# A change to a kernel

A Trainium2 kernel in raw Bass. Each change is traced through the code before it is run; then its result is given, and at the end why.

## The inputs

The reference program's inputs, by name, type and shape:

~~~text
x: float32 [3125, 64]
src: int32 [53125]
dst: int32 [53125]
edge_attr_32: float32 [53125, 32]
edge_type_3: int32 [53125]
edge_weight: float32 [53125]
L0_gnn_eps: float32 [3]
L0_gnn_W1: float32 [3, 64, 64]
L0_gnn_b1: float32 [3, 64]
L0_gnn_g1: float32 [3, 64]
L0_gnn_be1: float32 [3, 64]
L0_gnn_W2: float32 [3, 64, 64]
L0_gnn_b2: float32 [3, 64]
L0_gnn_g2: float32 [3, 64]
L0_gnn_be2: float32 [3, 64]
L0_gnn_bn_g: float32 [3, 64]
L0_gnn_bn_be: float32 [3, 64]
L1_gnn_W1: float32 [96, 128]
L1_gnn_b1: float32 [128]
L1_gnn_W2: float32 [128, 64]
L1_gnn_b2: float32 [64]
L1_gnn_W3: float32 [128, 128]
L1_gnn_b3: float32 [128]
L1_gnn_W4: float32 [128, 64]
L1_gnn_b4: float32 [64]
L2_gnn_Wl: float32 [64, 64]
L2_gnn_bl: float32 [64]
L2_gnn_Wa: float32 [32, 1]
L2_gnn_ba: float32 [1]
L2_gnn_Wd: float32 [64, 64]
L2_gnn_bd: float32 [64]
L2_gnn_Wf: float32 [192, 1]
L2_gnn_bf: float32 [1]
L3_gnn_weight: float32 [3, 64, 64]
L3_gnn_gamma: float32 [64]
L3_gnn_beta: float32 [64]
~~~

## The kernel

This version passes the check below. Parts that the changes do not touch are left out, as marked.

~~~python
import math
from contextlib import ExitStack, contextmanager
import concourse.bass as bass
from concourse import mybir
from concourse.alu_op_type import AluOpType as ALU
F32 = mybir.dt.float32
I32 = mybir.dt.int32
BF16 = mybir.dt.bfloat16
F16 = mybir.dt.float16
U16 = mybir.dt.uint16
ACT = mybir.ActivationFunctionType
AX = mybir.AxisListType.X
N = 3125
C = 64
E_EDGES = 53125
FE = 32
HID = 128
HEADS, HD = 4, 16
RELS = 3
TILE = 128
WIN = 32
NP_, NT = 125, 25
# ... lines 23 to 26 left out
BODY = 2 * HALF
T_GIVEN = -(-E_EDGES // (TILE * BODY)) * BODY
BLOCKS = -(-N // WIN)
T_SORTED = -(-(T_GIVEN + BLOCKS) // BODY) * BODY
CH = 4
NCH = -(-NT // CH)
ROW2 = C + 2 * HEADS + 2
FAR = 1 << 20
BIG = 1.0e30
# ... lines 36 to 42 stand in the diff
SLOTS = 128
SB = NT + 1
BLOCK_ROWS = SLOTS * SB
# ... lines 46 to 51 stand in the diff
P_B1, P_G1, P_BE1, P_B2, P_G2, P_BE2, P_BNG, P_BNB, P_EPS = range(0, 27, 3)
P_L1B3, P_BL, P_BD, P_GAMMA, P_BETA, P_BA, P_BF = range(27, 34)
P_WF, P_A1, P_A2, P_COLS = 34, 37, 41, 45
def cols(c):
    return slice(c * CH * NP_, min((c + 1) * CH, NT) * NP_)
def tiles(c):
    return range(c * CH, min((c + 1) * CH, NT))
class Chain:
    def __init__(self, eng, sem):
        self.eng, self.sem, self.n, self.i = eng, sem, 0, None
    def __call__(self, ins):
        ins.then_inc(self.sem, 1)
        self.n += 1
        if self.i is None:
            self.eng.wait_ge(self.sem, self.n)
        else:
            self.eng.wait_ge(self.sem, self.i * self.per + self.n)
    @contextmanager
    def loop(self, rounds, per):
        before = self.n
        with self.eng.Fori(0, rounds) as i:
            self.i, self.per = i, per
            yield i
            assert self.n == before + per, (self.n - before, per)
        self.i, self.n = None, before + per * rounds
class Carver:
    def __init__(self, whole, at=0):
        self.whole, self.at = whole, at
# ... lines 80 to 102 left out
def build(nc, I, out):
# ... lines 104 to 107 left out
    ids_out = dram("ids_out", [NT, 3, SB * SLOTS], F16)
    e1_out = dram("e1_out", [NT, SLOTS, SB * HID])
    deg_out = dram("deg_out", [2, NT, NP_])
    hot_out = dram("hot_out", [NT, SLOTS, SB * 128], BF16)
# ... lines 112 to 122 left out
    with ExitStack() as ctx:
        def sb(name, shape, dt=F32):
            return ctx.enter_context(nc.sbuf_tensor(name, shape, dt))
# ... lines 126 to 133 stand in the diff
        ones = sb("ones", [128, 128])
        zeros = sb("zeros", [128, BANK], BF16)
        prm = sb("prm", [128, P_COLS])
# ... lines 137 to 164 left out
        wz = sb("wz", [128, 4 * HID])
# ... lines 166 to 168 left out
        flag_f = sb("flag_f", [1, 2])
        flag = sb("flag", [1, 1], I32)
# ... lines 171 to 175 left out
        slot_row = keep([128, T_GIVEN], I32)
        rec_at = keep.at
        rec_in = keep([128, T_GIVEN, REC])
        rest_at = keep.at
        rk = Carver(arena, rec_at + 2 * QUARTER * REC)
        src_r, dst_r, dst_n, dst_w = (rk([128, T_GIVEN], I32) for _ in range(4))
        tile_no = rk([128, T_GIVEN], I32)
# ... lines 183 to 190 stand in the diff
        sh = Carver(arena, rest_at)
        recd = [sh([128, SB * REC]) for _ in range(2)]
        idt = [sh([128, 3, SB]) for _ in range(2)]
        idrow = [sh([3 * SB, SLOTS], F16) for _ in range(2)]
# ... lines 195 to 198 left out
        adj = [sh([128, NT, SLOTS], BF16) for _ in range(2)]
# ... lines 200 to 207 left out
        adj_in = [ring([128, NT, SLOTS], BF16) for _ in range(NA)]
# ... lines 209 to 335 left out
        vt = agg[0:HEADS, :]
        diag = work
# ... lines 338 to 344 stand in the diff
        def sem(name):
            if name in sems:
                return sems[name]
            if name not in branch_sems:
                if len(branch_sems) == len(by_branch):
                    by_branch.append(ctx.enter_context(nc.semaphore(f"branch{len(by_branch)}")))
                branch_sems[name] = by_branch[len(branch_sems)]
            return branch_sems[name]
# ... lines 353 to 363 left out
        V, A, M = nc.vector, nc.scalar.activation, nc.tensor.matmul
# ... lines 365 to 368 left out
        def norm_row(k, l, n):
            return tabn[:, 0:1, (3 * k + l) * C:(3 * k + l + 1) * C].to_broadcast([NP_, n, C])
        def half_tiles(i, h):
            return bass.ds(i * BODY + h * HALF, HALF)
# ... lines 373 to 379 stand in the diff
                     (xn[:, :, :], I["x"].rearrange("(i p) c -> p i c", p=NP_)),
                     (wgin[:, 0:3, :], I["L0_gnn_W1"].rearrange("l a b -> a l b")),
                     (wgin[:, 3:6, :], I["L0_gnn_W2"].rearrange("l a b -> a l b")),
                     (w1a, I["L1_gnn_W1"][0:C, :]), (w1b[0:FE, :], I["L1_gnn_W1"][C:C + FE, :]),
                     (w1b[FE:FE + 1, :], I["b1_row"]),
                     (w2[:, :], I["L1_gnn_W2"]), (w3a[:, :], I["L1_gnn_W3"][0:C, :]),
                     (w3b[:, :], I["L1_gnn_W3"][C:2 * C, :]), (w4[:, :], I["L1_gnn_W4"]),
                     (wl[:, :], I["L2_gnn_Wl"]), (wd[:, :], I["L2_gnn_Wd"]),
                     (wrel[:, :, :], I["L3_gnn_weight"].rearrange("r a b -> a r b")),
                     (brow[:, :], I["brow"])]
            loads += [(wz[FE * k:FE * k + FE, HID * k:HID * k + HID], I["L1_gnn_W1"][C:C + FE, :]) for k in range(4)]
            assert len(loads) == N_LOADS
            for to, of in loads:
                sp.dma_start(to, of).then_inc(sem("params"), 16)
        def block_rows(d):
            return recs[d * BLOCK_ROWS:(d + 1) * BLOCK_ROWS, :].rearrange("(p j) f -> p (j f)", j=SB)
        def sp_quarter(sp, q):
            sp.dma_start(rec_in[:, q * QUARTER:(q + 1) * QUARTER, :],
# ... lines 398 to 405 stand in the diff
            g.iota(iota_i[:, :], pattern=[[1, 128]], base=0, channel_multiplier=0).then_inc(sem("consts"), 1)
            g.iota(pidx_i[:, 0:1], pattern=[[0, 1]], base=0, channel_multiplier=1).then_inc(sem("consts"), 1)
            g.iota(tile_no, pattern=[[1, T_GIVEN]], base=0, channel_multiplier=0).then_inc(sem("consts"), 1)
# ... lines 409 to 415 stand in the diff
            d = dst_tm[0:E.ch, 0:E.nc, :]
            near = work[0:E.ch, 0, 0:E.nc, :]
            V.scalar_tensor_tensor(out=near, in0=d, scalar=float(FAR), in1=d, op0=ALU.is_lt,
                                   op1=ALU.mult).then_inc(sem("dve"), 1)
            chain.n += 1
            chain(V.tensor_reduce(base_f[0:E.ch, 0:E.nc], d, AX, ALU.min))
            chain(V.tensor_reduce(span[0:E.ch, 0:E.nc], near, AX, ALU.max))
            chain(V.tensor_tensor(span[0:E.ch, 0:E.nc], span[0:E.ch, 0:E.nc], base_f[0:E.ch, 0:E.nc],
                                  ALU.subtract))
            chain(V.tensor_scalar(base_f[0:E.ch, 0:E.nc], base_f[0:E.ch, 0:E.nc], float(N - 1), None,
                                  ALU.min))
            V.tensor_reduce(span[0:E.ch, 7:8], span[0:E.ch, 0:E.nc], AX, ALU.max)\
                .then_inc(sem("dve"), 1)
            chain.n += 1
        def dve_start(dve, chain):
            dve.wait_ge(sem("consts"), N_CONSTS)
            V.tensor_copy(iota_f[:, :], iota_i[:, :]).then_inc(sem("dve"), 1)
# ... lines 433 to 442 stand in the diff
            V.tensor_scalar(lower16, iota_f[:, :], pidx_f[:, 0:1], None, ALU.is_gt)
            chain(V.tensor_scalar(trash, pidx_f[:, 0:1], float(NT * BLOCK_ROWS), None, ALU.add))
            dve_rank(dve, chain)
        def dve_folds(dve, chain):
            dve.wait_ge(sem("params"), 16 * N_LOADS)
# ... lines 448 to 456 left out
            chain(V.tensor_tensor(fpq[:, 1:2], prm[0:C, P_WF + 1:P_WF + 2], prm[0:C, P_WF + 2:P_WF + 3],
                                  ALU.subtract))
            for k, of in ((0, fold[:, 2:5, :].rearrange("p a b -> p (a b)")), (9, prm[0:C, P_BNB:P_BNB + 3])):
                n = of.shape[1]
                chain(V.tensor_tensor(tabn[0:C, 1, k * C:(k + n) * C].rearrange("p (a b) -> p a b", b=C),
                                      ident[0:C, 0:C].unsqueeze(1).to_broadcast([C, n, C]),
                                      of.unsqueeze(2).to_broadcast([C, n, C]), ALU.mult))
# ... lines 464 to 468 left out
        def dve_rank(dve, chain):
            dve.wait_ge(sem("rank_in"), 64)
            for to, of in ((src_blk, src_r), (dst_blk, dst_r)):
                V.tensor_scalar(to, of, -float(NP_ // 2), 1.0 / NP_, ALU.add, ALU.mult).then_inc(sem("dve"), 1)
                chain.n += 1
            for step in (MAGIC, -MAGIC):
                dve.wait_ge(sem("dve"), chain.n)
                for to in (src_blk, dst_blk):
                    V.tensor_scalar(to, to, step, None, ALU.add).then_inc(sem("dve"), 1)
                    chain.n += 1
            dve.wait_ge(sem("dve"), chain.n)
            V.tensor_copy(src_h, src_blk).then_inc(sem("dve"), 1)
# ... lines 481 to 495 stand in the diff
            chain(V.tensor_tensor(test, dst_r, dst_w, ALU.is_ge))
            chain(V.tensor_reduce(broken[:, 1:2], test, AX, ALU.max))
            chain(V.scalar_tensor_tensor(out=test, in0=dst_blk, scalar=16.6, in1=tile_no, op0=ALU.mult,
                                         op1=ALU.subtract))
# ... lines 500 to 547 stand in the diff
                sp.dma_start(to, of).then_inc(sem("edges_in"), 16)
        def dve_edges(dve, chain, E):
            ch = E.ch
            b = base_f[0:ch, 0:E.nc]
            chain(V.tensor_scalar(bank_from[0:ch, 0:NB - 1], iota_f[0:ch, 1:NB], float(STEP), None, ALU.mult))
# ... lines 553 to 555 left out
            chain(V.tensor_tensor(cmp, b.unsqueeze(2).to_broadcast([ch, E.nc, NB - 1]),
                                  bank_from[0:ch, 0:NB - 1].unsqueeze(1).to_broadcast([ch, E.nc, NB - 1]), ALU.is_ge))
            chain(V.tensor_reduce(off_f[0:ch, 0:E.nc], cmp, AX, ALU.add))
            chain(V.scalar_tensor_tensor(out=off_f[0:ch, 0:E.nc], in0=off_f[0:ch, 0:E.nc], scalar=float(WIN),
                                         in1=b, op0=ALU.mult, op1=ALU.add))
            for c in range(E.nc):
                V.tensor_scalar(diag[0:ch, 0, c, 0:ch], ident[0:ch, 0:ch], base_f[0:ch, c:c + 1], None,
                                ALU.mult)
                V.tensor_scalar(diag[0:ch, 1, c, 0:ch], ident[0:ch, 0:ch], off_f[0:ch, c:c + 1], None,
# ... lines 565 to 583 left out
        def pe_edges(pe, E):
            for c in range(E.nc):
                pe.wait_ge(sem("diag_ready"), c + 1)
                M(bank(c, E.ch), ones[0:E.ch, :], diag[0:E.ch, 0, c, 0:E.ch], start=True, stop=True)
                M(bank(c, E.ch, 256)[0:1, :], ones[0:E.ch, 0:1], diag[0:E.ch, 1, c, 0:E.ch],
                  start=True, stop=True, skip_group_check=True).then_inc(sem("base_out"), 1)
        def pool_gather(pool, E, s, table, width):
            with pool.Fori(0, E.rounds) as i:
                for h in range(2):
                    pool.wait_ge(sem(f"staged{h}"), E.staged(s, i))
                    pool.sem_inc(sem("gather_started"), 1)
                    for k in range(HALF):
                        nc.gpsimd.indirect_dma_start(
                            out=rows[:, h, k, 0:width], out_offset=None, in_=table,
                            in_offset=bass.IndirectOffsetOnAxis(ap=stage[:, h, k:k + 1], axis=0))\
# ... lines 599 to 625 left out
        def dve_norm(dve, chain, q, after=None, base=None):
            base = 2 * q if base is None else base
            for part, (a, b) in enumerate(PARTS):
                if after is not None:
                    dve.wait_ge(*after(part))
# ... lines 631 to 640 left out
                dve.wait_ge(sem("ln_sd"), base + part + 1)
# ... lines 642 to 672 left out
        def ln3_root(act, part):
            a, b = PARTS3[part]
            act.wait_ge(sem("ln_var"), LN3 + part + 1)
            A(stat[:, 2, a:b], stat[:, 1, a:b], ACT.Sqrt).then_inc(sem("ln_sd"), 1)
        def ln3_end(dve, chain, part):
            a, b = PARTS3[part]
            dve.wait_ge(sem("ln_sd"), LN3 + part + 1)
# ... lines 680 to 694 left out
        def act_norm(act, q, base=None):
            base = 2 * q if base is None else base
            for part, (a, b) in enumerate(PARTS):
                act.wait_ge(sem("ln_var"), base + part + 1)
# ... lines 699 to 710 left out
        def pool_gin(pool, E):
            pool.wait_ge(sem("consts"), N_CONSTS)
# ... lines 713 to 778 left out
        def act_gin(act, E):
            act.wait_ge(sem("consts"), N_CONSTS)
# ... lines 781 to 887 left out
        def pe_edge(pe, E):
# ... lines 889 to 912 left out
            with pe.Fori(0, E.rounds) as i:
                for h in range(2):
                    at = pe_windows(pe, i, h)
                    pe.wait_ge(sem(f"attr_in{h}"), i * 16 + 16)
                    def project(p):
                        pe.wait_ge(sem("px_added"), i * 4 + (2 * h + p + 1))
                        for k in range(4 * p, 4 * p + 4):
                            ins = M(bank(7, HID, (k % 4) * HID),
                                    attr[:, h, k * TILE:(k + 1) * TILE], w1b[:, :], start=True, stop=True,
                                    skip_group_check=True)
# ... lines 923 to 954 left out
        def dve_edge(dve, chain, E):
# ... lines 956 to 987 left out
            dve_norm(dve, chain, 1, lambda part: (sem("m_ev"), (4, NCH)[part]))
        def act_edge(act, E):
# ... lines 990 to 1004 left out
            with act.Fori(0, E.rounds) as i:
                for h in range(2):
                    for p in range(2):
                        act.wait_ge(sem("px_added"), i * 4 + (2 * h + p + 2))
                        four = work[:, h, 4 * p:4 * p + 4, :]
                        A(four, four, ACT.Relu).then_inc(sem("relued"), 1)
# ... lines 1011 to 1032 left out
        def pe_made_weights(pe):
# ... lines 1034 to 1037 left out
            M(bank(7, 1, 256)[0:C, :], brow[:, 0:C], ones[0:1, 0:1], start=True, stop=True,
              skip_group_check=True).then_inc(sem("weights_made"), 1)
# ... lines 1040 to 1050 left out
            M(bank(6, C, 2 * HID)[0:NP_, :], ones[0:1, 0:NP_], brow[:, C:2 * C], start=True, stop=True,
              skip_group_check=True).then_inc(sem("weights_made"), 1)
# ... lines 1053 to 1112 left out
        def sp_att_tables(sp, E):
# ... lines 1114 to 1118 left out
            sp.dma_start(va_tab[N:N + WIN, :], I["nought"][:, 0:2 * HEADS]).then_inc(sem("va_tail"), 16)
# ... lines 1120 to 1122 left out
        def act_signs(act, chain, E):
            with chain.loop(E.rounds, 2) as i:
                for h in range(2):
                    act.wait_ge(sem(f"l_ready{h}"), i + 1)
                    A(msk[:, h], onehot[:, half_tiles(i, h), :], ACT.Copy, bias=-BIG, scale=BIG)\
                        .then_inc(sem("mask"), 1)
# ... lines 1129 to 1169 left out
        def dve_signs(dve, chain, E):
# ... lines 1171 to 1180 left out
            with chain.loop(E.rounds, 2 * HALF + 2) as i:
                for h in range(2):
# ... lines 1183 to 1199 left out
                    dve.wait_ge(sem("mask"), i * 2 + (h + 1))
                    wide = [TILE, HALF // 2, HEADS, WIN]
                    for p, done in enumerate(("l_half", f"l_ready{h}")):
                        four = slice(4 * p, 4 * p + 4)
# ... lines 1204 to 1210 left out
                    V.tensor_reduce(mxg[:, h, :], ps[:, 4 * BANK:6 * BANK].rearrange("p (a b) -> p a b", b=TILE),
                                    AX, ALU.max).then_inc(sem("l_max"), 1)
# ... lines 1213 to 1282 left out
        def pool_va(pool, E):
# ... lines 1284 to 1286 left out
            for c in range(E.nc):
                nc.gpsimd.indirect_dma_start(
                    out=winv[0:E.ch, c, :], out_offset=None, in_=va_tab,
                    in_offset=bass.IndirectOffsetOnAxis(ap=base_i[0:E.ch, c:c + 1], axis=0))\
# ... lines 1291 to 1505 left out
        def dve_rel(dve, chain, E):
# ... lines 1507 to 1538 left out
            dve_norm(dve, chain, 3, lambda part: (sem("y_ev"), (4, NCH)[part]))
# ... lines 1540 to 1551 left out
        def sp_out(sp, base=6):
            for part, (a, b) in enumerate(PARTS):
                sp.wait_ge(sem("xn_ready"), base + part + 1)
# ... lines 1555 to 1570 left out
        at_blk, first, held, before, full = (rest[:, 840 + k:841 + k] for k in range(5))
# ... lines 1572 to 1634 left out
        def act_sort(act):
            act.wait_ge(sem("consts"), N_CONSTS)
# ... lines 1637 to 1655 left out
                act.wait_ge(sem("attr_stored"), i * 16 + 16)
                A(attr_s, ps[0:FE, BANK:3 * BANK], ACT.Copy).then_inc(sem("attr_back"), 1)
            act.wait_ge(sem("attr_back"), T_SORTED // HALF + 1)
# ... lines 1659 to 1666 stand in the diff
                sp.dma_start(to, I[of]).then_inc(sem("edges_in"), 16)
            sp.wait_ge(sem("empty_ready"), 1)
# ... lines 1669 to 1671 left out
            with sp.Fori(0, T_GIVEN // HALF) as i:
                sp.wait_ge(sem("rec_free"), i + 1)
                sp.dma_start(rec[:, :, 4:RECORD], I["attr_r"][bass.ds(i * (HALF * TILE), HALF * TILE), :]
                             .rearrange("(k p) f -> p k f", p=TILE)).then_inc(sem("rec_attr"), 16)
            sp.wait_ge(sem("rec_free"), T_GIVEN // HALF + 1)
# ... lines 1677 to 1688 left out
        def pool_sort(pool):
            g = nc.gpsimd
            pool.wait_ge(sem("fb_start"), 1)
            g.memset(src_i[:, T_GIVEN:TM + BODY], 0).then_inc(sem("fb_consts"), 1)
            g.memset(rel_i[:, T_GIVEN:TM + BODY], 0).then_inc(sem("fb_consts"), 1)
            g.memset(rows[:, :, :, C:C + 1], 1.0).then_inc(sem("fb_consts"), 1)
            pool.wait_ge(sem("emptied"), 16 * (T_SORTED // HALF + 1))
            with pool.Fori(0, T_GIVEN // HALF) as i:
# ... lines 1697 to 1699 left out
                for k in range(HALF):
                    nc.gpsimd.indirect_dma_start(
                        out=records, out_offset=bass.IndirectOffsetOnAxis(ap=place_st[:, k:k + 1], axis=0),
                        in_=rec[:, k, :], in_offset=None).then_inc(sem("scattered_rec"), 16)
                pool.wait_ge(sem("scattered_rec"), i * (16 * HALF) + 16 * HALF)
                pool.sem_inc(sem("rec_free"), 1)
        def fits(eng):
            eng.wait_ge(sem("flag"), 1)
# ... lines 1708 to 1724 left out
        def act_passes(act, E):
# ... lines 1726 to 1728 left out
            act_signs(act, Chain(act, sem("act")), E)
# ... lines 1730 to 1750 left out
        def last_tile(d):
            return min((83 * d + 103) // 5, T_GIVEN - 1)
        def last_chunk(d):
            return last_tile(d) // CHUNK
        def groups(d):
# ... lines 1756 to 1772 stand in the diff
        DEGREES = 36
        STEPS = 26 * 2 + NT + 6
# ... lines 1775 to 1780 left out
        def tail_at(l, g, part):
            for i in range(NCH):
                c = NCH - 1 - i if l == 2 else i
                p = NT - 1 - tiles(c)[0] if l == 2 else tiles(c)[-1]
                if at_step(l, p) + (1 if l == 0 else 2) + part == g:
# ... lines 1786 to 1792 stand in the diff
            sp.wait_ge(sem("weights_made"), 7)
            for to, of in ((w3_rows[C:C + 1, :], b23[:, :]), (watt[C + 1:C + 2, :], batt[:, :]),
                           (xt_rows[C + 1:C + 2, :], ones[0:NT, 0:NP_]), (w1a_rows[C + 1:C + 2, :], I["b1_row"])):
                sp.dma_start(to, of).then_inc(sem("rows_in"), 16)
            ahead = 0
# ... lines 1798 to 1805 stand in the diff
                    sp.dma_start(recd[d % 2], block_rows(d)).then_inc(sem(f"block_in{d % 2}"), 16)
                    filed = (last_chunk(d) + 1) * CHUNK * REC
                    while ahead < NA and ahead + 2 <= d and (ahead + 1) * NT * SLOTS // 2 <= filed:
# ... lines 1809 to 1811 left out
                if step >= 1:
# ... lines 1813 to 1820 left out
                    sp.dma_start(ids_out[d].rearrange("k (j e) -> (k j) e", e=SLOTS), idrow[d % 2])\
# ... lines 1822 to 1854 left out
        def dve_shadow(dve, chain):
# ... lines 1856 to 1862 left out
            for step in range(STEPS):
# ... lines 1864 to 1885 left out
                if 1 <= step <= NT:
# ... lines 1887 to 1890 left out
                    ends = idrow[d % 2][0:SB, :]
# ... lines 1892 to 1912 left out
        def pe_shadow(pe):
            for c in range(NCH):
                pe_y(pe, -1, c, c)
            for step in range(STEPS):
                if step < NT:
# ... lines 1918 to 1929 left out
                    for g in range(7):
# ... lines 1931 to 1934 left out
                        for k, j in enumerate(sb_tiles(g)):
                            to = bank(4 + n % 2, SLOTS, k * SLOTS)
                            ins = M(to, hot_s[d % 2][:, j, :], hot_d[d % 2][:, j, :], start=True, stop=j != d,
                                    skip_group_check=True)
                            if j == d:
                                ins = M(to, hot_s[d % 2][:, NT, :], hot_d[d % 2][:, NT, :], start=False, stop=True,
                                        skip_group_check=True)
# ... lines 1942 to 1992 left out
        def act_shadow(act):
# ... lines 1994 to 1996 left out
            for step in range(STEPS):
                if step < NT:
# ... lines 1999 to 2008 left out
                    A(idrow[d % 2], bank(0, SLOTS)[0:3 * SB, :], ACT.Copy).then_inc(sem("ids_turned"), 1)
# ... lines 2010 to 2100 left out
        def pe_y(pe, l, i, c):
            if l < 0:
                if c == 0:
                    pe.wait_ge(sem("params"), 16 * N_LOADS)
# ... lines 2105 to 2129 left out
        def dve_low(dve, l, i, c):
            n = (l + 1) * NCH + i
            dve.wait_ge(sem("y_mid"), n + 1)
            V.tensor_tensor(y_parts(l, c)[:, :, 2 * C:3 * C], y_rest[:, 0:chunk(c), :], y_parts(l, c)[:, :, C:2 * C],
                            ALU.subtract).then_inc(sem("y_low"), 1)
# ... lines 2135 to 2202 left out
        def pe_degrees(pe):
            pe.wait_ge(sem("deg_made"), 1)
            nc.tensor.transpose(bank(5, NP_)[0:2 * NT, :], deg[:, 2:4, :].rearrange("p k i -> p (k i)"),
                                ident[0:NP_, 0:NP_]).then_inc(sem("deg_turned"), 1)
# ... lines 2207 to 2256 left out
        def pe_edge2(pe):
# ... lines 2258 to 2273 left out
            for step in range(E_STEPS):
                if step < G7:
# ... lines 2276 to 2280 left out
                    for k, j in enumerate(groups(d)[g]):
                        for piece in range(PIECES):
                            ins = M(bank(step % 4, HID, k * HID), src_hot[d % 2][0:NP_, j * SLOTS:(j + 1) * SLOTS],
                                    px[:, block_of(d, j), piece, :], start=piece == 0, stop=piece == 2,
                                    skip_group_check=True)
# ... lines 2286 to 2335 left out
        def dve_split(dve, bank_of, high, mid, low, left):
            for c in range(NCH):
                at = slice(c * CH, c * CH + chunk(c))
                dve.wait_ge(sem("tab_high"), c + 1)
                V.tensor_tensor(left(c), bank_of(c), high(at), ALU.subtract).then_inc(sem("tab_left"), 1)
                dve.wait_ge(sem("tab_mid"), c + 1)
                V.tensor_tensor(low(at), left(c), mid(at), ALU.subtract).then_inc(sem("tab_low"), 1)
# ... lines 2343 to 2473 left out
        def tables_att(dve, d):
# ... lines 2475 to 2479 left out
            V.tensor_scalar(hot_st[d % HS], row_s, pidx_f[:, 0:1], None, ALU.is_equal).then_inc(sem("rows_hot"), 1)
# ... lines 2481 to 2507 left out
        def pe_attention(pe):
            pe.wait_ge(sem("tab_low"), NCH + NCH)
            def gather(d, q):
# ... lines 2511 to 2515 left out
                for k, j in enumerate(sevens(d)[q]):
                    for piece in range(PIECES):
                        ins = M(bank(h_bank(n), UW, k * UW), hot_st[d % HS][0:NP_, j * SLOTS:(j + 1) * SLOTS],
                                p3[:, block_of(d, j), piece, 0:UW], start=piece == 0, stop=piece == 2,
                                skip_group_check=True)
                ins.then_inc(sem("h_got"), 1)
            def scatter(d, q):
# ... lines 2523 to 2530 left out
                for k, j in enumerate(halves(d)[q]):
                    ins = M(bank(6 + d % 2, NP_)[0:ROW, :], xmsg[n % 3][:, k, :],
                            hot32[(7 * d + j // 4) % NH][:, j % 4, 0:NP_], start=j == 0, stop=j == NT,
                            skip_group_check=True)
                ins.then_inc(sem("x_summed"), 1)
            for step in range(NT + 4):
                m = step - 3
                if 1 <= step <= NT:
# ... lines 2539 to 2543 left out
                    nc.tensor.transpose(bank(2, SLOTS)[0:NK, :], su_d[d % 2].rearrange("p k j -> p (k j)"),
                                        ident[:, :]).then_inc(sem("su_turned"), 1)
# ... lines 2546 to 2559 left out
                if 2 <= step <= NT + 1:
# ... lines 2561 to 2566 left out
                    for j in range(SB):
                        ins = M(bank(3, 12, 12 * j), hot_n[d % HN][:, j, :], picked[:, :, j], start=True, stop=True,
                                skip_group_check=True)
# ... lines 2570 to 2582 left out
                if 2 <= step <= NT + 1:
                    d = step - 2
                    pe.wait_ge(sem("peak_made"), d + 1)
                    for j in range(SB):
                        ins = M(bank(3, 12, 12 * j), hot_dt[d % HD_][0:NP_, j * SLOTS:(j + 1) * SLOTS],
                                hi(peak3[d % 2].rearrange("p t k -> p (t k)")), start=True, stop=True,
                                skip_group_check=True)
# ... lines 2590 to 2669 left out
        def dve_attention(dve, chain):
# ... lines 2671 to 2688 left out
            for step in range(NT + 5):
# ... lines 2690 to 2726 left out
                if 2 <= step <= NT + 1:
# ... lines 2728 to 2741 left out
                    V.tensor_tensor(third, second, hi(second), ALU.subtract).then_inc(sem("peak_made"), 1)
# ... lines 2743 to 2763 left out
                if 1 <= step <= NT:
# ... lines 2765 to 2768 left out
                    V.tensor_tensor(third, second, hi(second), ALU.subtract).then_inc(sem("sel_made"), 1)
# ... lines 2770 to 2772 left out
                if 2 <= step <= NT + 1:
# ... lines 2774 to 2778 left out
                    V.tensor_tensor(over, alpha[d % 4], over, ALU.subtract).then_inc(sem("over_made"), 1)
# ... lines 2780 to 2812 left out
        def pe_rel2(pe):
            for step in range(NCH + 1):
                if step < NCH:
                    c = step
                    part = sum(tiles(c)[-1] >= b for a, b in PARTS3)
                    pe.wait_ge(sem("xn_ready"), LN3 + part + 1)
# ... lines 2819 to 2904 left out
        def dve_rel2(dve, chain):
# ... lines 2906 to 2956 left out
            for step in range(G4 + LAG + 2):
                bn_step(step)
                if step < G4:
# ... lines 2960 to 2968 left out
                    V.tensor_tensor(
                        xrel[q % 3][:, 0, 0:m, :], bank(q % 4, m * C).rearrange("p (j f) -> p j f", f=C),
                        w_all[:, d, HALF * g:HALF * g + m].unsqueeze(2).to_broadcast([128, m, C]),
                        ALU.mult).then_inc(sem("r_made"), 1)
                d, at = divmod(step - LAG - 1, 4)
                if at == 0 and 1 <= d <= NT:
                    d -= 1
                    dve.wait_ge(sem("r_summed"), 4 * d + 4)
                    V.tensor_reduce(swh, bank(4 + d % 2, 3 * C)[0:NP_, :].rearrange("p (t f) -> p f t", t=3), AX,
# ... lines 2978 to 2983 left out
        def sp_fast(sp):
            sp_shadow(sp)
            sp_edge2(sp)
            sp_attention(sp)
# ... lines 2988 to 2994 stand in the diff
            act_made_weights(act)
            act_shadow(act)
            act_edge2(act)
# ... lines 2998 to 3004 stand in the diff
                            wgin[:, 3:6, :].rearrange("p a b -> p (a b)"), tabn[0:C, 0, 0:3 * C], ALU.mult)\
                .then_inc(sem("w2_scaled"), 1)
            dve_shadow(dve, chain)
            dve_edge2(dve, chain)
# ... lines 3009 to 3015 stand in the diff
            pe_edge2(pe)
            pe_attention(pe)
# ... lines 3018 to 3025 left out
                sp_sort(sp)
                sp_passes(sp, ordered)
# ... lines 3028 to 3033 stand in the diff
                pool_sort(pool)
                pool_passes(pool, ordered)
# ... lines 3036 to 3043 left out
        def _(dve):
            nonlocal dve_regs
            dve_regs = [dve.alloc_register(f"base{k}") for k in range(HALF)]
            chain = Chain(dve, sem("dve"))
# ... lines 3048 to 3065 left out
def lay_out(inputs):
# ... lines 3067 to 3072 left out
    for at, name in ((P_B1, "L0_gnn_b1"), (P_G1, "L0_gnn_g1"), (P_BE1, "L0_gnn_be1"), (P_B2, "L0_gnn_b2"),
                     (P_G2, "L0_gnn_g2"), (P_BE2, "L0_gnn_be2"), (P_BNG, "L0_gnn_bn_g"),
                     (P_BNB, "L0_gnn_bn_be")):
# ... lines 3076 to 3078 left out
    for at, name in ((P_BL, "L2_gnn_bl"), (P_BD, "L2_gnn_bd"),
                     (P_GAMMA, "L3_gnn_gamma"), (P_BETA, "L3_gnn_beta")):
# ... lines 3081 to 3086 left out
    flat = np.pad(a["dst"], (0, pad + TILE), constant_values=FAR).astype(np.int32)
# ... lines 3088 to 3122 left out
~~~

## The check

Each version is built for the chip and then run in the instruction-level simulator with its race detector on. The run must end, and the outputs must be finite and agree with the reference within bounds. A version can fail by a data race, a semaphore race, a deadlock, NaN or inf, wrong values, a read of memory that it has not written, or a refusal by the build. The simulator fills memory that was never written with NaN and refuses most reads of bytes that still belong to an earlier tile.

## Change 1, to the kernel above

~~~diff
--- before.py
+++ after.py
@@ -36,7 +36,7 @@
 NEG_SLOPE = 0.01
 BN_C = 1.0 / (1.0 + 1e-05) ** 0.5
 N_LOADS = 20
-N_CONSTS = 9
+N_CONSTS = 11
 ARENA = 35200
 NA = 9
 NH = 8
@@ -46,6 +46,7 @@
 REC = 4 + FE
 QUARTER = T_GIVEN // 4
 CHUNK = 8
+RANKED = (QUARTER, T_GIVEN - QUARTER)
 MAGIC = 12582912.0
 PIECES = 3
 YP = PIECES * C + 4
@@ -126,8 +127,8 @@
         TM = T_SORTED
         ident = sb("ident", [128, 128])
         iota_f = sb("iota_f", [128, 128])
-        pidx_i = sb("pidx_i", [128, 4], I32)
-        pidx_f = sb("pidx_f", [128, 4])
+        pidx_i = sb("pidx_i", [128, 5], I32)
+        pidx_f = sb("pidx_f", [128, 5])
         jmask = sb("jmask", [128, WIN])
         kmask = sb("kmask", [128, HEADS])
         m4 = sb("m4", [128, 4])
@@ -183,8 +184,10 @@
         src_blk, dst_blk, test, rank_f = (rk([128, T_GIVEN]) for _ in range(4))
         rank_i, high_i = (rk([128, T_GIVEN], I32) for _ in range(2))
         src_h, dst_h = (rk([128, T_GIVEN], F16) for _ in range(2))
-        oh_src, oh_dst = (rk([128, NT, T_GIVEN], F16) for _ in range(2))
-        run = rk([128, NT * T_GIVEN + 4], F16)
+        oh_part = [rk([128, NT, n], F16) for n in RANKED]
+        run_part = [rk([128, NT * n + 4], F16) for n in RANKED]
+        oh_dst = rk([128, NT, T_GIVEN], F16)
+        carry, sel4 = rk([128, NT], F16), rk([128, NT])
         lower16, ones16 = rk([128, 128], F16), rk([128, 128], F16)
         broken, trash, limit = rk([128, 4]), rk([128, 1]), rk([NT, NT])
         padding = rk([128, SB * REC])
@@ -338,7 +341,7 @@
         pe_regs = dve_regs = None
         def bank(b, n=BANK, off=0):
             return ps[:, b * BANK + off:b * BANK + off + n]
-        START = ("rank_in", "padded", "params", "consts", "pool", "dve", "ranked", "counted", "flag")
+        START = ("rank_in", "padded", "params", "consts", "dve", "ranked", "counted", "flag", "filed0", "filed1")
         sems = {name: ctx.enter_context(nc.semaphore(name)) for name in START}
         by_branch = []
         branch_sems = {}
@@ -373,7 +376,8 @@
         def sp_start(sp):
             for to, of in ((src_r, "src_e"), (dst_r, "dst_e"), (dst_n, "dst_next"), (dst_w, "dst_far")):
                 sp.dma_start(to, I[of]).then_inc(sem("rank_in"), 16)
-            sp.wait_ge(sem("consts"), 2)
+            sp.dma_start(rec_in[:, 0:QUARTER, :], I["rec_e"][:, 0:QUARTER, :]).then_inc(sem("padded"), 16)
+            sp.wait_ge(sem("consts"), 3)
             for d in range(NT):
                 sp.dma_start(block_rows(d), padding).then_inc(sem("padded"), 16)
             loads = [(prm[:, :], I["params"]), (xt[:, :], I["x_t"]),
@@ -398,8 +402,8 @@
                          I["rec_e"][:, q * QUARTER:(q + 1) * QUARTER, :]).then_inc(sem(f"rec_in{q}"), 16)
         def pool_start(pool):
             g = nc.gpsimd
-            chain = Chain(pool, sem("pool"))
-            chain(g.memset(padding, 0.0))
+            g.memset(padding, 0.0).then_inc(sem("consts"), 1)
+            pool.wait_ge(sem("consts"), 1)
             g.memset(padding.bitcast(I32).rearrange("p (j f) -> p j f", f=REC)[:, :, 0:2], FAR)\
                 .then_inc(sem("consts"), 1)
             g.memset(wz[:, :], 0.0).then_inc(sem("consts"), 1)
@@ -409,7 +413,8 @@
             g.memset(ones[:, :], 1.0).then_inc(sem("consts"), 1)
             g.memset(ones16, 1.0).then_inc(sem("consts"), 1)
             g.memset(zeros[:, :], 0.0).then_inc(sem("consts"), 1)
-            chain(g.memset(ident[:, :], 0.0))
+            g.memset(ident[:, :], 0.0).then_inc(sem("consts"), 1)
+            pool.wait_ge(sem("consts"), N_CONSTS - 1)
             g.affine_select(out=ident[:, :], in_=ident[:, :], compare_op=ALU.not_equal, fill=1.0,
                             base=0, pattern=[[-1, 128]], channel_multiplier=1).then_inc(sem("consts"), 1)
         def dve_min_max(dve, chain, E):
@@ -433,10 +438,12 @@
             V.tensor_scalar(pidx_i[:, 1:2], pidx_i[:, 0:1], 31, None, ALU.bitwise_and).then_inc(sem("dve"), 1)
             V.tensor_scalar(pidx_i[:, 2:3], pidx_i[:, 0:1], 5, None, ALU.logical_shift_right)\
                 .then_inc(sem("dve"), 1)
-            chain.n += 3
+            V.tensor_scalar(pidx_i[:, 4:5], pidx_i[:, 0:1], 2, None, ALU.logical_shift_right)\
+                .then_inc(sem("dve"), 1)
+            chain.n += 4
             chain(V.tensor_scalar(pidx_i[:, 3:4], pidx_i[:, 0:1], 3, None, ALU.bitwise_and))
             chain(V.tensor_copy(pidx_f[:, :], pidx_i[:, :]))
-            for mask, n, c in ((jmask, WIN, 1), (kmask, HEADS, 2), (m4, 4, 3)):
+            for mask, n, c in ((jmask, WIN, 1), (kmask, HEADS, 2), (m4, 4, 3), (sel4, NT, 4)):
                 V.tensor_scalar(mask[:, :], iota_f[:, 0:n], pidx_f[:, c:c + 1], None, ALU.is_equal)
             V.tensor_copy(iota16[:, :], iota_f[:, :])
             V.memset(one16[:, :], 1.0)
@@ -481,15 +488,25 @@
             chain.n += 1
             chain(V.tensor_scalar(dst_h, dst_blk, 100.0, None, ALU.min))
             for k in range(NT):
-                ins = V.tensor_scalar(oh_src[:, k, :], src_h, float(k), None, ALU.is_equal)
-            V.memset(run[:, 0:1], 0.0)
+                ins = V.tensor_scalar(oh_part[0][:, k, :], src_h[:, 0:QUARTER], float(k), None, ALU.is_equal)
+            for part in range(2):
+                V.memset(run_part[part][:, 0:1], 0.0)
             chain(ins)
+            dve_scan(0).then_inc(sem("ranked"), 1)
+            for k in range(NT):
+                V.tensor_scalar(oh_part[1][:, k, :], src_h[:, QUARTER:T_GIVEN], float(k), None, ALU.is_equal)
             for k in range(NT):
                 ins = V.tensor_scalar(oh_dst[:, k, :], dst_h, float(k), None, ALU.is_equal)
             ins.then_inc(sem("ranked"), 1)
-            flat = oh_src.rearrange("p k t -> p (k t)")
-            V.tensor_tensor_scan(run[:, 1:1 + NT * T_GIVEN], flat, flat, 0.0, ALU.add, ALU.bypass)\
-                .then_inc(sem("ranked"), 1)
+            dve.wait_ge(sem("ranked"), 2)
+            dve_places(dve, chain, 0)
+            dve.wait_ge(sem("ranked"), 3)
+            chain(dve_scan(1))
+            ends = run_part[0][:, 0:NT * QUARTER].rearrange("p (k t) -> p k t", t=QUARTER)
+            begins = run_part[1][:, 0:NT * RANKED[1]].rearrange("p (k t) -> p k t", t=RANKED[1])
+            V.tensor_tensor(carry[:, 0:NT - 1], ends[:, 1:NT, 0], begins[:, 0:NT - 1, 0], ALU.subtract)
+            V.tensor_tensor(carry[:, NT - 1:NT], run_part[0][:, NT * QUARTER:NT * QUARTER + 1],
+                            begins[:, NT - 1, 0:1], ALU.subtract).then_inc(sem("ranked"), 1)
             chain(V.memset(broken, 0.0))
             chain(V.tensor_tensor(test, dst_r, dst_n, ALU.is_gt))
             chain(V.tensor_reduce(broken[:, 0:1], test, AX, ALU.max))
@@ -500,48 +517,86 @@
             chain(V.tensor_reduce(broken[:, 2:3], test, AX, ALU.min))
             chain(V.tensor_scalar(broken[:, 2:3], broken[:, 2:3], -20.7, None, ALU.is_lt))
             chain(V.tensor_scalar(limit, ident[0:NT, 0:NT], float(SLOTS), float(SLOTS), ALU.mult, ALU.add))
-            dve.wait_ge(sem("counted"), 1)
-            chain(V.tensor_tensor(test[0:NT, 0:NT], bank(0, NT)[0:NT, :], limit, ALU.is_gt))
+            dve.wait_ge(sem("counted"), 2)
+            four = test[0:4 * NT, 0:4 * NT].rearrange("p (k j) -> p k j", j=4)
+            V.tensor_scalar(four[:, :, 0], bank(0, NT)[0:4 * NT, :], m4[0:4 * NT, 0:1], None, ALU.mult)
+            chain(V.tensor_tensor(four[:, :, 1:4],
+                                  bank(0, 3 * NT, 128)[0:4 * NT, :].rearrange("p (k j) -> p k j", j=3),
+                                  m4[0:4 * NT, 1:4].unsqueeze(1).to_broadcast([4 * NT, NT, 3]), ALU.mult))
+            V.tensor_reduce(test[0:4 * NT, 128:128 + NT], four, AX, ALU.add).then_inc(sem("ranked"), 1)
+            dve.wait_ge(sem("counted"), 3)
+            chain(V.tensor_tensor(test[0:NT, 0:NT], bank(0, NT, 256)[0:NT, :], limit, ALU.is_gt))
             V.tensor_reduce(broken[0:NT, 3:4], test[0:NT, 0:NT], AX, ALU.max).then_inc(sem("ranked"), 1)
-            dve.wait_ge(sem("counted"), 2)
-            chain(V.tensor_reduce(flag_f[:, 0:1], bank(7, 4)[0:1, :], AX, ALU.add))
+            dve.wait_ge(sem("counted"), 4)
+            chain(V.tensor_reduce(flag_f[:, 0:1], bank(7, 4, 128)[0:1, :], AX, ALU.add))
             V.tensor_scalar(flag[:, :], flag_f[:, 0:1], 0.5, None, ALU.is_lt).then_inc(sem("flag"), 1)
-        def dve_places(dve, chain):
+        def dve_scan(part):
+            flat = oh_part[part].rearrange("p k t -> p (k t)")
+            return V.tensor_tensor_scan(run_part[part][:, 1:1 + NT * RANKED[part]], flat, flat, 0.0, ALU.add,
+                                        ALU.bypass)
+        def rank_bank(part, k):
+            n = RANKED[part]
+            return bank(1 + k // 4, n, k % 4 * n) if part == 0 else bank(1 + k % 6, n)
+        def dve_places(dve, chain, part):
+            at = slice(0, QUARTER) if part == 0 else slice(QUARTER, T_GIVEN)
             for k in range(NT):
-                dve.wait_ge(sem("rank_mm"), k + 1)
-                V.copy_predicated(rank_f, oh_src[:, k, :].bitcast(U16), bank(1 + k % 6, T_GIVEN))\
-                    .then_inc(sem("rank_taken"), 1)
-                dve.wait_ge(sem("rank_taken"), k + 1)
-            chain(V.tensor_copy(rank_i, rank_f))
-            chain(V.tensor_scalar(high_i, rank_i, 7, None, ALU.logical_shift_right))
-            chain(V.tensor_scalar(high_i, high_i, 1, None, ALU.bitwise_and))
-            chain(V.tensor_scalar(rank_i, rank_i, SLOTS - 1, None, ALU.bitwise_and))
-            chain(V.tensor_tensor(test, src_blk, dst_blk, ALU.is_equal))
-            chain(V.tensor_tensor(test, test, high_i, ALU.mult))
-            chain(V.tensor_scalar(rank_f, src_blk, -1.0, float(NT), ALU.mult, ALU.add))
-            chain(V.tensor_tensor(rank_f, rank_f, test, ALU.mult))
-            chain(V.tensor_tensor(rank_f, rank_f, src_blk, ALU.add))
-            chain(V.scalar_tensor_tensor(out=rank_f, in0=dst_blk, scalar=float(BLOCK_ROWS), in1=rank_f, op0=ALU.mult,
-                                         op1=ALU.add))
-            chain(V.scalar_tensor_tensor(out=rank_f, in0=rank_i, scalar=float(SB), in1=rank_f, op0=ALU.mult,
-                                         op1=ALU.add))
-            V.tensor_scalar(slot_row, rank_f, trash, None, ALU.min).then_inc(sem("places_made"), 1)
+                if part == 0:
+                    if k == 0:
+                        dve.wait_ge(sem("counted"), 1)
+                    chain(V.copy_predicated(rank_f[:, at], oh_part[0][:, k, :].bitcast(U16), rank_bank(0, k)))
+                else:
+                    dve.wait_ge(sem("rank_mm"), k + 1)
+                    V.copy_predicated(rank_f[:, at], oh_part[1][:, k, :].bitcast(U16), rank_bank(1, k))\
+                        .then_inc(sem("rank_taken"), 1)
+                    dve.wait_ge(sem("rank_taken"), k + 1)
+            chain(V.tensor_copy(rank_i[:, at], rank_f[:, at]))
+            chain(V.tensor_scalar(high_i[:, at], rank_i[:, at], 7, None, ALU.logical_shift_right))
+            chain(V.tensor_scalar(high_i[:, at], high_i[:, at], 1, None, ALU.bitwise_and))
+            chain(V.tensor_scalar(rank_i[:, at], rank_i[:, at], SLOTS - 1, None, ALU.bitwise_and))
+            chain(V.tensor_tensor(test[:, at], src_blk[:, at], dst_blk[:, at], ALU.is_equal))
+            chain(V.tensor_tensor(test[:, at], test[:, at], high_i[:, at], ALU.mult))
+            chain(V.tensor_scalar(rank_f[:, at], src_blk[:, at], -1.0, float(NT), ALU.mult, ALU.add))
+            chain(V.tensor_tensor(rank_f[:, at], rank_f[:, at], test[:, at], ALU.mult))
+            chain(V.tensor_tensor(rank_f[:, at], rank_f[:, at], src_blk[:, at], ALU.add))
+            chain(V.scalar_tensor_tensor(out=rank_f[:, at], in0=dst_blk[:, at], scalar=float(BLOCK_ROWS),
+                                         in1=rank_f[:, at], op0=ALU.mult, op1=ALU.add))
+            chain(V.scalar_tensor_tensor(out=rank_f[:, at], in0=rank_i[:, at], scalar=float(SB), in1=rank_f[:, at],
+                                         op0=ALU.mult, op1=ALU.add))
+            V.tensor_scalar(slot_row[:, at], rank_f[:, at], trash, None, ALU.min)\
+                .then_inc(sem("places_made" if part else "ranked"), 1)
         def pe_start(pe):
             pe.wait_ge(sem("consts"), N_CONSTS)
             pe.wait_ge(sem("ranked"), 1)
-            for t in range(T_GIVEN):
-                ins = M(bank(0, NT)[0:NT, :], oh_src[:, :, t], oh_dst[:, :, t], start=t == 0, stop=t == T_GIVEN - 1)
+            pe_rank(pe, 0)
+            pe.wait_ge(sem("ranked"), 2)
+            by_quarter = oh_dst.rearrange("p k (j u) -> p (k j) u", u=QUARTER)
+            rest_src = oh_part[1].rearrange("p k (j u) -> p (k j) u", u=QUARTER)
+            for u in range(QUARTER):
+                M(bank(0, NT)[0:4 * NT, :], by_quarter[:, :, u], oh_part[0][:, :, u], start=u == 0,
+                  stop=u == QUARTER - 1, skip_group_check=True)
+                ins = M(bank(0, 3 * NT, 128)[0:4 * NT, :], by_quarter[:, :, u], rest_src[:, :, u], start=False,
+                        stop=u == QUARTER - 1, skip_group_check=True)
             ins.then_inc(sem("counted"), 1)
-            pe.wait_ge(sem("ranked"), 3)
-            M(bank(7, 4)[0:1, :], ones[:, 0:1], broken, start=True, stop=True).then_inc(sem("counted"), 1)
-        def pe_places(pe):
-            pe.wait_ge(sem("ranked"), 2)
+            pe.wait_ge(sem("ranked"), 5)
+            M(bank(0, NT, 256)[0:NT, :], sel4[0:4 * NT, :], test[0:4 * NT, 128:128 + NT], start=True, stop=True)\
+                .then_inc(sem("counted"), 1)
+            pe.wait_ge(sem("ranked"), 6)
+            M(bank(7, 4, 128)[0:1, :], ones[:, 0:1], broken, start=True, stop=True).then_inc(sem("counted"), 1)
+        def pe_rank(pe, part):
+            n = RANKED[part]
             for k in range(NT):
-                if k >= 6:
+                if part and k >= 6:
                     pe.wait_ge(sem("rank_taken"), k - 5)
-                M(bank(1 + k % 6, T_GIVEN), lower16, oh_src[:, k, :], start=True, stop=False)
-                M(bank(1 + k % 6, T_GIVEN), ones16, run[:, k * T_GIVEN:(k + 1) * T_GIVEN], start=False, stop=True)\
-                    .then_inc(sem("rank_mm"), 1)
+                M(rank_bank(part, k), lower16, oh_part[part][:, k, :], start=True, stop=False, skip_group_check=True)
+                if part:
+                    M(rank_bank(part, k), ones16, carry[:, k:k + 1].to_broadcast([128, n]), start=False, stop=False,
+                      skip_group_check=True)
+                ins = M(rank_bank(part, k), ones16, run_part[part][:, k * n:(k + 1) * n], start=False, stop=True,
+                        skip_group_check=True)
+                if part:
+                    ins.then_inc(sem("rank_mm"), 1)
+            if part == 0:
+                ins.then_inc(sem("counted"), 1)
         def sp_edges(sp, E):
             for to, of in ((src_i[:, 0:E.t], E.src), (dst_i[:, 0:E.t], E.dst), (rel_i[:, 0:E.t], E.rel),
                            (wgt[:, 0:E.t], E.wgt)):
@@ -1659,8 +1714,10 @@
             act.wait_ge(sem("attr_stored"), 16 * (T_SORTED // HALF + 1))
             act.sem_inc(sem("dst_back"), 1)
         def sp_sort(sp):
-            sp.wait_ge(sem("counted"), 2)
-            sp.wait_ge(sem("padded"), 16 * NT)
+            sp.wait_ge(sem("counted"), 4)
+            sp.wait_ge(sem("padded"), 16 * NT + 16)
+            for k in range(2):
+                sp.wait_ge(sem(f"filed{k}"), 16 * CHUNK * len(range(k, QUARTER // CHUNK, 2)))
             sp.sem_inc(sem("fb_start"), 1)
             for to, of in ((src_i[:, 0:T_GIVEN], "src_e"), (dst_i[:, 0:T_GIVEN], "dst_e"),
                            (rel_i[:, 0:T_GIVEN], "rel_e"), (wgt[:, 0:T_GIVEN], "wgt_e")):
@@ -1756,17 +1813,21 @@
             return [range(4 * g, min(4 * g + 4, SB)) for g in range(7)]
         def sb_tiles(g):
             return range(4 * g, min(4 * g + 4, NT))
-        def pool_records(pool):
-            pool.wait_ge(sem("places_made"), 1)
-            pool.wait_ge(sem("padded"), 16 * NT)
-            for c in range(T_GIVEN // CHUNK):
-                pool.wait_ge(sem(f"rec_in{((c + 1) * CHUNK - 1) // QUARTER}"), 16)
-                if c >= 4:
-                    pool.wait_ge(sem(f"filed{c % 4}"), 16 * CHUNK * (c // 4))
+        def pool_records(pool, part):
+            if part == 0:
+                pool.wait_ge(sem("ranked"), 3)
+                pool.wait_ge(sem("padded"), 16 * NT + 16)
+            else:
+                pool.wait_ge(sem("places_made"), 1)
+            for c in (range(QUARTER // CHUNK), range(QUARTER // CHUNK, T_GIVEN // CHUNK))[part]:
+                if part:
+                    pool.wait_ge(sem(f"rec_in{((c + 1) * CHUNK - 1) // QUARTER}"), 16)
+                if c >= 2:
+                    pool.wait_ge(sem(f"filed{c % 2}"), 16 * CHUNK * (c // 2))
                 for t in range(c * CHUNK, (c + 1) * CHUNK):
                     nc.gpsimd.indirect_dma_start(
                         out=recs, out_offset=bass.IndirectOffsetOnAxis(ap=slot_row[:, t:t + 1], axis=0),
-                        in_=rec_in[:, t, :], in_offset=None).then_inc(sem(f"filed{c % 4}"), 16)
+                        in_=rec_in[:, t, :], in_offset=None).then_inc(sem(f"filed{c % 2}"), 16)
         OPEN = 4
         READY = 5 * CH
         LAST_E1 = 40
@@ -1786,7 +1847,7 @@
                     return i, c
             return None, None
         def sp_shadow(sp):
-            for q in range(4):
+            for q in range(1, 4):
                 if q == 2:
                     sp.wait_ge(sem("places_made"), 1)
                 sp_quarter(sp, q)
@@ -1798,8 +1859,8 @@
             for step in range(NT + 1):
                 if step < NT:
                     d = step
-                    for c in range(max(0, last_chunk(d) - 3), last_chunk(d) + 1):
-                        sp.wait_ge(sem(f"filed{c % 4}"), 16 * CHUNK * (c // 4 + 1))
+                    for c in range(max(0, last_chunk(d) - 1), last_chunk(d) + 1):
+                        sp.wait_ge(sem(f"filed{c % 2}"), 16 * CHUNK * (c // 2 + 1))
                     if d >= 2:
                         sp.wait_ge(sem("ids_made"), d - 1)
                         sp.wait_ge(sem("attr_packed"), d - 1)
@@ -2988,7 +3049,7 @@
             sp_rel2(sp)
             sp_out(sp, LN4)
         def pool_fast(pool):
-            pool_records(pool)
+            pool_records(pool, 1)
             pool_edge2(pool)
             pool_rel2(pool)
         def act_fast(act):
@@ -2998,7 +3059,7 @@
             act_attention(act)
             act_rel2(act)
         def dve_fast(dve, chain):
-            dve_places(dve, chain)
+            dve_places(dve, chain, 1)
             dve_folds(dve, chain)
             dve.wait_ge(sem("weights_made"), 7)
             V.tensor_tensor(wgin[:, 3:6, :].rearrange("p a b -> p (a b)"),
@@ -3009,7 +3070,8 @@
             dve_attention(dve, chain)
             dve_rel2(dve, chain)
         def pe_fast(pe):
-            pe_places(pe)
+            pe.wait_ge(sem("ranked"), 4)
+            pe_rank(pe, 1)
             pe_made_weights(pe)
             pe.wait_ge(sem("w2_scaled"), 1)
             pe_shadow(pe)
@@ -3028,6 +3090,7 @@
         @block.gpsimd
         def _(pool):
             pool_start(pool)
+            pool_records(pool, 0)
             with pool.If(fits(pool)), branch(fast_sems):
                 pool_fast(pool)
             with pool.Else(), branch(sorted_sems):
~~~

### Trace

1. The hunks in order:
- `N_CONSTS` 9 to 11. `RANKED` is new.
- `pidx_i`/`pidx_f` gain column 4.
- `oh_src` and `run` are split into `oh_part` and `run_part`; `carry` and `sel4` are added in `rk`.
- Semaphore `pool` leaves `START`; `filed0` and `filed1` join it.
- SP loads `rec_in` quarter 0 early on `padded`, and waits `consts` 3.
- Pool's start chain moves onto `consts`.
- DVE: masks with `sel4`, two scans, a places call per part, `carry`, and a folded count in `test` and bank 0.
- PE: `pe_rank` per part in banks 1–7, counts in bank 0, flag sum at bank 7 offset 128.
- `sp_sort` waits more; `pool_records` is split with two `filed` semaphores; `sp_shadow` and the fast bodies follow.

2. Sizes. `HALF` is not printed. With HALF = 8, BODY is 16, T_GIVEN is 416, QUARTER 104 and RANKED (104, 312). QUARTER // CHUNK = 13 exactly, and there are 52 chunks.

3. `consts`. Pool increments: padding 1, FAR 2, wz 3, two iotas and tile_no 6, ones 7, ones16 8, zeros 9, ident 10, affine_select 11. The FAR memset waits for 1, so padding has landed. SP's wait for 3 covers FAR and wz. The affine_select waits for `N_CONSTS - 1` = 10, which includes the ident memset. Everyone else waits for 11, and 11 is reached.

4. `dve_start`. The increments by hand are iota_f and columns 1, 2 and 4, so `chain.n += 4` agrees. Column 4 is p >> 2 and is copied to `pidx_f` before `sel4` reads it. `sel4[p,k]` is 1 where p//4 = k.

5. `ranked`, all from DVE: scan 0 gives 1, last `oh_dst` 2, `slot_row` part 0 3, carry 4, folded reduce 5, broken 6. `counted`, all from PE: part 0 ranks 1, counts 2, fold 3, flag sum 4. Is there a cycle? PE needs ranked 1, gives counted 1; DVE reaches ranked 2 without PE, then needs counted 1 and gives 3 and 4; PE needs ranked 2 and gives counted 2; DVE gives 5, PE counted 3, DVE 6, PE counted 4, DVE flag. Pool needs ranked 3 and padded. Nothing waits backwards.

6. PSUM in part 0. `rank_bank(0,k)` is bank 1 + k//4 at (k%4)*104: k=0 is bank 1 columns 0–103, k=3 ends at column 415, k=24 is bank 7 columns 0–103. Each k is a start and one accumulate, back to back. Does the next k's start harm its neighbour? The Trainium skill's PSUM page says only bits are cleared, not data, and the earlier group is already closed. DVE reads only after counted 1, when PE is working in bank 0. Part 1 reuses banks 1–6 after ranked 4, later than the part 0 reads, and k >= 6 waits `rank_taken` k-5.

7. Counts in bank 0. The second matmul always has `start=False`. At u=0 the first matmul, with 100 output partitions, clears the bank's bits over all four quadrants; the second then overwrites columns 128–202 and later adds. Stale data does not enter. Row 4k+j holds destination block k, quarter j; the first output has source quarter 0, the second has columns (k', j') for quarters 1–3. Multiplying by `m4` keeps j' matching j, the reduce adds four, and `sel4` adds rows of one k: a [25, 25] count, transposed from before. `limit` is symmetric, so the comparison is unchanged. `test` columns 0–99 and 128–152 are written before they are read; the reduce follows a chained wait, and the unsignalled multiply by `m4` is ahead of that one in the FIFO DVE queue. PE reads after ranked 5.

8. Is the rank still consistent across parts? Scan index i holds the sum before element i, with column 0 memset for both. Part 0 gives P0(k) + position. Part 1 raw gives P1(k) + position; `carry[k]` = run0[(k+1)*104] - run1[k*312], so the sum is P0(k+1) + position, which continues k's part 0 numbering. For k=24, run0[2600] is the scan's last written element. Old ranks also carried a per-k offset, and the code uses rank modulo 128 or 256 only. Per-partition values stay within 416, exact in F16. The carry is written by two ops after `chain(dve_scan(1))`; the second signals ranked 4, awaited by `pe_fast`.

9. `dve_places`. Part 0 uses columns 0–103 of `rank_f`, `rank_i`, `high_i`, `test`, each step chained. Part 1 writes `slot_row` 104–415 while Pool may still read 0–103: disjoint. Part 1's `test` writes follow the flag, hence counted 4, so PE has finished with `test`.

10. `filed`. Pool issues chunk c after `filed{c%2}` >= 128*(c//2). c=2 waits for chunk 0; c=13 waits filed1 >= 768, chunks 1,3,...,11; c=51 waits filed1 >= 3200, 25 odd chunks. So one chunk per semaphore is in flight, and a value cannot be met by a later chunk. SP at d=0: last_tile 20, chunk 2; it waits filed1 128 and filed0 256. Chunks c-1 and c cover all before. At the end both reach 26 × 128 = 3328. In `sp_sort` the lengths are 7 and 6, total 13.

11. `rec_in` quarter 0 lies below `rk`, which starts two quarters in, so the early load does not touch the ranking tables. `padded` totals 16*25 + 16 = 416, and both waits ask for the full sum. Quarters 2 and 3 still wait `places_made`, after the last copy from `oh_part[1]`. Part 1 chunk 13 waits `rec_in1`, loaded by SP's q=1.

12. Space. Words in `rk`: 4992 for the T_GIVEN vectors, 10400 for one-hots, 5204 for the two runs, then about 13 + 25 + 128 + 4 + 1 + 25 + 936: near 21.7k. With 7488 + 416 before it, about 29.6k of 35200; the earlier `keep` is unprinted, but growth is only some 40 words. `carry` is 25 F16, an odd half-word count. How `Carver` rounds that is in left-out lines, so this stays open without evidence of a fault.

13. Fallback. `sp_sort` holds `fb_start` until both filed counts and padded are complete, so the early scatters have ended before Pool's sort writes. The first lines of some fallback bodies are left out. `slot_row` is clamped by `trash`, as before.

14. Weighing. Counts, banks and semaphores all close. The riskiest new access is the `start=False` count in bank 0, closed by `start=u == 0` of the matmul just before it; next is the odd-sized `carry`, whose carving is unseen. The forecast is that the version passes.

Verdict before the run: it passes the check (chance of passing: 78 in 100).

### Result

The version passed the check. It also gave the right result on a Trainium2 chip.

## Why change 1 passed

A near version failed with a data race:

~~~text
RaceCondition: Single-core race (core 0)
WRITE(wz) without proper synchronization with prior op WRITE(wz) which is Pool instruction #7, but this WRITE is only synchronized with Pool instructions through #6. The current op is SDMA packets on HWDGE queue of SP (qSPDynamicHW) engines 0,1,2,3,4,5,6,7,8,9,10,11,12,13,14,15 (#46 on engine 0).
Prior Instruction I-1539 :  PL Memset out=[dt.float32@wz_set:[[512, 128], [1, 512]]] mode=Const constant=0  update:S[consts]++1
[cut]
~~~

From that version to this one:

~~~diff
--- before.py
+++ after.py
@@ -378,5 +378,5 @@
                 sp.dma_start(to, I[of]).then_inc(sem("rank_in"), 16)
             sp.dma_start(rec_in[:, 0:QUARTER, :], I["rec_e"][:, 0:QUARTER, :]).then_inc(sem("padded"), 16)
-            sp.wait_ge(sem("consts"), 2)
+            sp.wait_ge(sem("consts"), 3)
             for d in range(NT):
                 sp.dma_start(block_rows(d), padding).then_inc(sem("padded"), 16)
@@ -522,9 +522,9 @@
             V.tensor_scalar(four[:, :, 0], bank(0, NT)[0:4 * NT, :], m4[0:4 * NT, 0:1], None, ALU.mult)
             chain(V.tensor_tensor(four[:, :, 1:4],
-                                  bank(7, 3 * NT, 256)[0:4 * NT, :].rearrange("p (k j) -> p k j", j=3),
+                                  bank(0, 3 * NT, 128)[0:4 * NT, :].rearrange("p (k j) -> p k j", j=3),
                                   m4[0:4 * NT, 1:4].unsqueeze(1).to_broadcast([4 * NT, NT, 3]), ALU.mult))
             V.tensor_reduce(test[0:4 * NT, 128:128 + NT], four, AX, ALU.add).then_inc(sem("ranked"), 1)
             dve.wait_ge(sem("counted"), 3)
-            chain(V.tensor_tensor(test[0:NT, 0:NT], bank(0, NT, 128)[0:NT, :], limit, ALU.is_gt))
+            chain(V.tensor_tensor(test[0:NT, 0:NT], bank(0, NT, 256)[0:NT, :], limit, ALU.is_gt))
             V.tensor_reduce(broken[0:NT, 3:4], test[0:NT, 0:NT], AX, ALU.max).then_inc(sem("ranked"), 1)
             dve.wait_ge(sem("counted"), 4)
@@ -575,9 +575,9 @@
                 M(bank(0, NT)[0:4 * NT, :], by_quarter[:, :, u], oh_part[0][:, :, u], start=u == 0,
                   stop=u == QUARTER - 1, skip_group_check=True)
-                ins = M(bank(7, 3 * NT, 256)[0:4 * NT, :], by_quarter[:, :, u], rest_src[:, :, u], start=u == 0,
+                ins = M(bank(0, 3 * NT, 128)[0:4 * NT, :], by_quarter[:, :, u], rest_src[:, :, u], start=False,
                         stop=u == QUARTER - 1, skip_group_check=True)
             ins.then_inc(sem("counted"), 1)
             pe.wait_ge(sem("ranked"), 5)
-            M(bank(0, NT, 128)[0:NT, :], sel4[0:4 * NT, :], test[0:4 * NT, 128:128 + NT], start=True, stop=True)\
+            M(bank(0, NT, 256)[0:NT, :], sel4[0:4 * NT, :], test[0:4 * NT, 128:128 + NT], start=True, stop=True)\
                 .then_inc(sem("counted"), 1)
             pe.wait_ge(sem("ranked"), 6)
~~~

The easiest place to break is the count on `consts`. Before the change, `chain(g.memset(padding, 0.0))` used the separate semaphore `pool`, so a wait for 2 on `consts` covered the FAR memset and `g.memset(wz[:, :], 0.0)`. Now the padding memset increments `consts` too, so 2 means padding and FAR only, and `wz` is the third increment.

SP needs the third one: the `loads` list writes slices of `wz`, and `sp.dma_start(to, of)` is issued behind that wait. `sp.wait_ge(sem("consts"), 3)` therefore orders the memset before those DMAs.

The near version kept the wait at 2. Its message names a WRITE of `wz` by SP's DMA queue against the prior Pool memset of `wz` (instruction #7), with synchronisation only through #6, which fits a count one short. The rule is the code's own counting, applied by the race checker: where a direct wait on the producing engine's compute increments is all that orders one engine's DMAs behind that engine's instructions, as here, it must cover the increment of every producer whose bytes are touched next, or that of a later compute instruction of the producing engine. No run of the near version on a chip is shown.

The other new counts also hold: 1 before the FAR memset, 10 before `affine_select`, 11 at the waits for `N_CONSTS`, `ranked` 1 to 6 and `counted` 1 to 4 without a cycle.

The trace in hindsight. The forecast was right. Step 3 decided it: it counts padding 1, FAR 2, wz 3 and says "SP's wait for 3 covers FAR and wz", which is what the near version lacks. It did not spell out that SP's `loads` write `wz`, and step 14 ranked the bank 0 count as riskier.

Step 2's HALF of 8, and the sizes built on it, rested on a left-out line. Step 12 left open how `Carver` places the 25 F16 values of `carry`, and step 13 left fallback bodies unseen; the pass shows that the kernel builds, but does not show which branch ran.

To carry over. When an instruction that had its own semaphore is moved onto a shared one, recount every wait on the shared semaphore, including waits for small early values, and list which buffers each waiter then touches.
